# A change to a kernel

A Trainium2 kernel in raw Bass. Each change is traced through the code before it is run; then its result is given, and at the end why.

## The inputs

From the reference program:

~~~python
kernel_name = 'mk_gnn_resnorm_d2_gnn_r8_81a827'
~~~

The reference program's inputs, by name, type and shape:

~~~text
x: float32 [6250, 128]
src: int32 [100000]
dst: int32 [100000]
edge_attr_128: float32 [100000, 128]
edge_type_100: int32 [100000]
L0_gnn_fc_w: float32 [512, 128]
L0_gnn_attn: float32 [100, 4, 128]
L1_gnn_W: float32 [128, 128]
L1_gnn_b: float32 [128]
L1_gnn_a1_w: float32 [128]
L1_gnn_a1_b: float32 [1]
L1_gnn_a2_w: float32 [128]
L1_gnn_a2_b: float32 [1]
~~~

## The kernel

This version passes the check below. Parts that the changes do not touch are left out, as marked.

~~~python
from contextlib import ExitStack
import concourse.bass as bass
from concourse import mybir
ALU = mybir.AluOpType
ACT = mybir.ActivationFunctionType
AX = mybir.AxisListType
F32 = mybir.dt.float32
BF16 = mybir.dt.bfloat16
I32 = mybir.dt.int32
U16 = mybir.dt.uint16
F16 = mybir.dt.float16
P = 128
N = 6250
E = 100000
NP = P * -(-N // P)
BN = 122
BMUL, BSHIFT = 2149, 18
NS = -(-N // BN)
NX = NS * BN
# ... lines 20 to 25 stand in the diff
EP = G0 * GE
T0 = G0 * TG
HALF = T0 // 2
G1 = 8 * -(-(G0 + NS) // 8)
G1_LEAST = 8 * -(-G0 // 8)
T1 = G1 * TG
W = 64
NREL, NH = 100, 4
D4 = NH * P
SLOTS = 4
S1 = 8
LAG = 3
AHEAD = 5
HROW = P + 2
HX = P + 3
OROW = P + 1
BIG = 1.0e30
SLOPE0, SLOPE1, EPS = 0.2, 0.01, 1e-5
J = 32
# ... lines 45 to 47 left out
CH = -(-T1 // P)
TS = CH * P * P
TRASH = 2 * TS
# ... lines 51 to 57 stand in the diff
        def sem(name):
            return ctx.enter_context(nc.semaphore(name))
        def sems(name, n):
            return [sem(f"{name}{i}") for i in range(n)]
        base_dram = nc.dram_tensor("base_dram", (2, G0), I32).ap()
        table = nc.dram_tensor("sorted_edges", (TRASH + NS * J, 1), F32).ap()
        h_dram = nc.dram_tensor("h_rows", (NX, HROW), F32).ap()
        loc_dram = nc.dram_tensor("sorted_sources", (TS // GE, GE), BF16).ap()
        iota_i = sb("iota_i", [P, 2 * P], I32)
        iota_row = sb("iota_row", [P, P])
        iota_ci = sb("iota_ci", [P, 1], I32)
        iota_col = sb("iota_col", [P, 1])
        neg_col = sb("neg_col", [P, 1])
        ident = sb("ident", [P, P])
# ... lines 72 to 77 left out
        eps_col = sb("eps_col", [P, 1])
# ... lines 79 to 81 left out
        wt_sb = sb("wt_sb", [P, HX])
        b_rep = sb("b_rep", [P, HX])
        a_rep = sb("a_rep", [P, 2, P])
        a_col = sb("a_col", [P, 2])
        ab_rep = sb("ab_rep", [P, 2])
# ... lines 87 to 101 left out
        first = sb("first", [NS, 1])
# ... lines 103 to 107 left out
        tot_i = sb("tot_i", [NS, 1], I32)
        n_live = sb("n_live", [P, 1])
        more_groups = sb("more_groups", [P, 1], I32)
# ... lines 111 to 116 stand in the diff
        arena = sb("arena", [P, NS * T0 // 2])
# ... lines 118 to 123 stand in the diff
        accT = sb("accT", [P, max(NP + W, NX)])
        stats = sb("stats", [BN, NS, 6])
        mv = sb("mv", [BN, NS, 2])
# ... lines 127 to 133 stand in the diff
        rel_oh = sb("rel_oh", [NREL, 2, GE], BF16)
        xg = sb("xg", [P, SLOTS, TG, HROW])
        pks = sb("pks", [P, SLOTS, TG], I32)
# ... lines 137 to 153 left out
        dm = sb("dm", [P, 4])
# ... lines 155 to 158 left out
        ss = rank_pay[:, :, :].rearrange("p a k -> p (a k)")[:, 0:CH * P].bitcast(I32)
# ... lines 160 to 165 left out
        tab = w_flat[:, 0:2 * CH * P].rearrange("p (s k) -> p s k", s=2)
        tab_sum = e_sb[:, :, :, :].rearrange("p s u k -> p (s u k)")[:, 0:CH * P]
# ... lines 168 to 177 left out
        loc_i = y_high[:, 0:CH * P].bitcast(I32)
        loc_b = hs[:, :, :].rearrange("p a k -> p (a k)")[:, GE:GE + CH * P // 2].bitcast(BF16)
# ... lines 180 to 187 left out
        ssf = y_high[:, 0:CH * P]
        s1_rest = accT[:, 0:G1]
        both = z_flat[:, 0:CH * P].bitcast(I32)
        msg_flat = msg[:, :, :, :].rearrange("p s u k -> p (s u k)")
        blk_f, live = [msg_flat[:, j * G1:(j + 1) * G1] for j in range(2)]
# ... lines 193 to 195 left out
        before = accT[0:NS, 2 * GE:2 * GE + T0]
# ... lines 197 to 199 left out
        off = e_sb[:, 1, :, :].rearrange("p u k -> p (u k)").bitcast(F16)[:, 0:T0]
# ... lines 201 to 211 stand in the diff
        s_const = sem("s_const")
# ... lines 213 to 227 left out
        n_rs = sem("n_rs")
        fin_act = sem("fin_act")
        fin_dve = sem("fin_dve")
        s_picked = sem("s_picked")
        s_pk = sem("s_pk")
        e_in = sems("e_in", SLOTS)
        rel_in = sems("rel_in", 2)
        xg_in = sems("xg_in", SLOTS)
        sc_in = sems("sc_in", SLOTS)
# ... lines 237 to 242 left out
        r_done = sem("r_done")
# ... lines 244 to 250 stand in the diff
        pk_ready = sem("pk_ready")
# ... lines 252 to 269 left out
        meet_turn = sem("meet_turn")
# ... lines 271 to 282 stand in the diff
        h_out = sem("h_out")
# ... lines 284 to 289 left out
        g_in = sems("g_in", S1)
        i1_ready = sem("i1_ready")
        s1_ready = sem("s1_ready")
        s_loc = sem("s_loc")
        loc_out = sem("loc_out")
# ... lines 295 to 307 left out
        h_scaled = sem("h_scaled")
# ... lines 309 to 314 stand in the diff
            return eng.value_load(passes[0:1, 0:1], min_val=1, max_val=MAX_PASSES)
# ... lines 316 to 318 left out
        def meet(eng, p):
            eng.sem_inc(pass_end, 1)
            eng.wait_ge(pass_go, p + 1)
            eng.sem_inc(meet_turn, 1)
        block = ctx.enter_context(nc.Block())
        @block.sync
        def _(sp):
            sp.dma_start(src_i[:, :], src_pg).then_inc(s_load, 16)
# ... lines 327 to 334 left out
            for j, (col, bias) in enumerate(((a2, a2b), (a1, a1b))):
                sp.dma_start(a_col[:, j:j + 1], col.rearrange("(k o) -> k o", o=1)).then_inc(s_load, 16)
                sp.dma_start(ab_rep[:, j:j + 1],
                             bias.rearrange("(o k) -> o k", o=1).to_broadcast([P, 1])).then_inc(s_load, 16)
# ... lines 339 to 344 left out
            sp.wait_ge(s_fillm, 1)
# ... lines 346 to 351 stand in the diff
                    sp.wait_ge(f_done, 2 * (g - SLOTS + 1))
                sp.dma_start(e_sb[:, k % SLOTS, :, :],
                             e[bass.ds(g * P, P), :].rearrange("p (u k) -> p u k", u=TG)).then_inc(e_in[k % SLOTS], 16)
                if k >= 2 or not lead:
                    sp.wait_ge(rel_absd, g - 1)
                sp.dma_start(rel_sb[:, k % 2, :],
                             rel_g[bass.ds(g, 1), :].to_broadcast([NREL, GE])).then_inc(rel_in[k % 2], 16)
            with sp.Fori(0, pass_count(sp)) as p:
# ... lines 360 to 364 left out
                for k in range(SLOTS):
                    sp.wait_ge(sc_in[k], PASS_SC * (p + 1))
                    sp.sem_inc(sp_turn, 1)
                sp.wait_ge(pass_end, 4)
# ... lines 369 to 417 stand in the diff
            pool.iota(iota_i[:, :], pattern=[[1, 2 * P]], base=0, channel_multiplier=0).then_inc(s_iota, 1)
            pool.iota(iota_ci[:, :], pattern=[[0, 1]], base=0, channel_multiplier=1).then_inc(s_iota, 1)
            pool.wait_ge(s_filled, 16)
            def group(g, k, lead):
# ... lines 422 to 424 left out
                pool.sem_inc(pool_turn, 1)
# ... lines 426 to 437 left out
            with pool.Fori(0, pass_count(pool)) as p:
# ... lines 439 to 448 left out
                for k in range(SLOTS):
# ... lines 450 to 456 stand in the diff
                    pool.wait_ge(o_done, g - S1 + 1)
                pool.sem_inc(pool_turn, 1)
# ... lines 459 to 461 left out
            more = group_count(pool)
# ... lines 463 to 468 left out
        def _(act):
# ... lines 470 to 476 left out
            def relation(g, k, lead):
# ... lines 478 to 480 left out
                nc.scalar.activation(rel_abs[:, :], rel_sb[:, k % 2, :], ACT.Abs,
                                     bias=neg_col[0:NREL, :]).then_inc(rel_absd, 1)
# ... lines 483 to 485 left out
                nc.scalar.activation(rel_oh[:, k % 2, :], rel_abs[:, :], ACT.Relu, bias=1.0,
                                     scale=-1.0).then_inc(rel_ready, 1)
# ... lines 488 to 492 left out
            def blocks(g, k, lead):
                if k >= 2 or not lead:
                    act.wait_ge(r_done, g - 1)
                for u in range(TG):
                    ins = nc.scalar.activation(boh[:, k % 2, u, :],
# ... lines 498 to 517 left out
            with act.Fori(0, pass_count(act)) as p:
# ... lines 519 to 529 left out
                act.wait_ge(rel_ready, G0)
# ... lines 531 to 542 stand in the diff
                    act.wait_ge(g_in[k], 16 * TG + (g - k - S1) * 8)
                nc.scalar.activation(idx1[:, k, :], sd[:, bass.ds(g * TG, TG)], ACT.Copy).then_inc(i1_ready, 1)
            def block_s1(g, k, lead):
                if not lead:
                    act.wait_ge(sm_done, g - S1 + 1)
                nc.scalar.activation(mparts[:, k, 0, :], s1_parts[:, bass.ds(g, 1), :].rearrange("p o c -> p (o c)"),
                                     ACT.Copy).then_inc(s1_ready, 1)
            def penalty(g, k, lead):
# ... lines 551 to 553 left out
                nc.scalar.activation(pen[:, k % 2, :], mT[:, k % 2, :], ACT.Identity, bias=neg_big[:, :],
                                     scale=BIG).then_inc(pen_ready, 1)
            def decays(g, k, lead):
                act.wait_ge(m_ready, g + 1)
                if k >= 4 or not lead:
                    act.wait_ge(st_ready, g - 3)
                nc.scalar.activation(decay[:, k % 4:k % 4 + 1], dm[:, k % 4:k % 4 + 1], ACT.Exp).then_inc(decay_ready, 1)
# ... lines 561 to 565 left out
            def scale(g, k, lead):
                act.wait_ge(pr_ready, g + 1)
# ... lines 568 to 574 stand in the diff
                    probs(g - 1, (k - 1) % S1, lead)
                    scale(g - 1, (k - 1) % S1, lead)
                    decays(g - 1, (k - 1) % S1, lead)
            more = group_count(act)
            tail = act.snap(more + (G1_LEAST - S1))
# ... lines 580 to 594 left out
            for k in range(S1):
                if k < S1 - AHEAD:
                    idx(tail + (k + AHEAD), k + AHEAD, False)
                    block_s1(tail + (k + AHEAD), k + AHEAD, False)
                step1(tail + k, k, False, k == S1 - 1)
# ... lines 600 to 613 stand in the diff
                pe.wait_ge(s_oh, q + 1)
                for hf in range(2):
                    mm = pe.matmul(WP[hf][0:NS, 0:HALF], sel[:, NS - 1 - q:2 * NS - 1 - q],
                                   onehot[:, q, hf * HALF:(hf + 1) * HALF], start=(q == 0), stop=(q == NS - 1))
            mm.then_inc(s_cnt, 1)
            pe.wait_ge(s_pad, 1)
            pe.matmul(EPS_T[0:NS, 0:1], tri[0:NS, 0:NS], pad_f[:, :], start=True, stop=True).then_inc(s_bb, 1)
            pe.wait_ge(s_long, 1)
            pe.matmul(AP_[:, 0:NS], ones[0:NS, :], long_diag[:, :], start=True, stop=True).then_inc(s_longd, 1)
            pe.wait_ge(s_ge, 1)
            pe.wait_ge(s_passes, 1)
            pe.matmul(AP_[:, 0:G1], ones[0:NS, :], ge[:, :], start=True, stop=True).then_inc(s_bb, 1)
            pe.wait_ge(s_tb, 1)
            for q in range(NS):
                if q >= 2:
                    pe.wait_ge(s_picked, q - 1)
                for hf in range(2):
                    pe.matmul(FP[q % 2][:, hf, 0:HALF], tri_b[:, :], onehot[:, q, hf * HALF:(hf + 1) * HALF],
                              start=True, stop=False)
                    mm = pe.matmul(FP[q % 2][:, hf, 0:HALF], ident_b[:, q:q + 1].to_broadcast([P, P]),
                                   off[:, hf * HALF:(hf + 1) * HALF], start=False, stop=True)
# ... lines 635 to 640 stand in the diff
                if u == 0:
# ... lines 642 to 644 left out
                mm = pe.matmul(FP[u // 2][:, u % 2, :], e_sb[:, k, u, :], fc_sb[:, :],
                               start=True, stop=True)
                if u % 2 == 1:
                    mm.then_inc(f_done, 1)
# ... lines 649 to 652 left out
                for j in range(3):
                    mm = pe.matmul(WP[u % 2][:, :], rel_oh[:, k % 2, u * P:(u + 1) * P], at_p[:, j, :],
                                   start=(j == 0), stop=(j == 2))
                mm.then_inc(w_done, 1)
            def aggregate(g, k, lead):
# ... lines 658 to 661 left out
                for u in range(TG):
                    mm = pe.matmul(AP_[:, 0:W], msg[:, k % 2, u, :], doh[:, k % 2, u, :], start=(u == 0),
                                   stop=(u == TG - 1))
                mm.then_inc(agg_done, 1)
            def compact(g, k, lead):
# ... lines 667 to 670 left out
                for u in range(TG):
                    mm = pe.matmul(EPS_T[0:NS, 0:J], boh[:, k % 2, u, :], joh[:, k % 2, u, :],
# ... lines 673 to 682 left out
            with pe.Fori(0, pass_count(pe)) as p:
# ... lines 684 to 689 left out
                aggregate(G0 - 1, SLOTS - 1, False)
# ... lines 691 to 722 stand in the diff
            pe.wait_ge(l1_ready, 1)
            def rows(g, k, lead):
# ... lines 725 to 727 left out
                for u in range(TG):
                    mm = pe.matmul(FP[k % 2][:, 0, u * P:(u + 1) * P], hg[k][:, u, P + 1:P + 2].to_broadcast([P, P]),
                                   ident[:, :], start=True, stop=True)
                mm.then_inc(rows_done, 1)
            def back(g, k, lead):
# ... lines 733 to 736 left out
                for u in range(TG):
                    mm = pe.matmul(EPS_T[:, u * 2 * PARTS3:(u + 1) * 2 * PARTS3], mT[:, k % 2, u * P:(u + 1) * P],
                                   mparts[:, k, :, :].rearrange("p c a -> p (c a)"), start=True, stop=True)
                mm.then_inc(sm_done, 1)
            def attend(g, k, lead):
# ... lines 742 to 745 left out
                for u in range(TG):
                    mm = pe.matmul(AP_[:, 0:P + 1], spots[k % 4][:, u, :], hg[k][:, u, 0:P + 1],
# ... lines 748 to 768 left out
        def _(dve):
            v = nc.vector
            steps = [0]
            def link(ins):
                steps[0] += 1
                ins.then_inc(dve_step, 1)
                dve.wait_ge(dve_step, steps[0])
# ... lines 776 to 788 left out
            link(v.tensor_copy(iota_col[:, :], iota_ci[:, :]))
            v.tensor_scalar(neg_col[:, :], iota_col[:, :], -1.0, None, ALU.mult)
            v.tensor_scalar(trash[:, :], iota_col[0:NS, :], float(J), float(TRASH), ALU.mult, ALU.add)
# ... lines 792 to 800 stand in the diff
            v.tensor_tensor(bas_f[:, 1, :], bas_f[:, 1, :], bas_f[:, 0, :], ALU.subtract).then_inc(s_basef, 1)
            link(v.tensor_scalar(bk_i[:, :], src_i[:, :], BMUL, None, ALU.mult))
            link(v.tensor_scalar(bk_i[:, :], bk_i[:, :], BSHIFT, None, ALU.arith_shift_right))
            link(v.tensor_copy(bk_b[:, :], bk_i[:, :]))
            for q in range(NS):
                v.tensor_scalar(onehot[:, q, :], bk_b[:, :], float(q), None, ALU.is_equal).then_inc(s_oh, 1)
# ... lines 807 to 846 left out
            v.tensor_scalar(shift[:, :], passes[:, :], float(J), float(J), ALU.mult, ALU.subtract).then_inc(s_passes, 1)
            dve.wait_ge(s_passes, 1)
            link(v.scalar_tensor_tensor(first[:, :], first[:, :], shift[0:NS, 0:1], trash[:, :], ALU.add, ALU.subtract))
# ... lines 850 to 855 stand in the diff
            dve.wait_ge(s_bb, 2)
            link(v.tensor_copy(blk_f[:, :], AP_[:, 0:G1]))
            v.tensor_scalar(bg[:, :], blk_f[0:NS, :], iota_col[0:NS, 0:1], None, ALU.is_equal)
# ... lines 859 to 864 stand in the diff
            link(v.tensor_scalar(more_groups[:, :], n_live[:, :], float(S1 - 1), None, ALU.add))
            link(v.tensor_scalar(more_groups[:, :], more_groups[:, :], S1.bit_length() - 1, S1.bit_length() - 1,
                                 ALU.arith_shift_right, ALU.logical_shift_left))
            v.tensor_scalar(more_groups[:, :], more_groups[:, :], G1_LEAST, None, ALU.subtract).then_inc(s_count, 1)
            for q in range(NS):
# ... lines 870 to 872 left out
                v.copy_predicated(pos[q % 2].rearrange("p (a c) -> p a c", a=2),
                                  onehot[:, q, :].bitcast(U16).rearrange("p (a c) -> p a c", a=2),
                                  FP[q % 2][:, :, 0:HALF]).then_inc(s_picked, 1)
            dve.wait_ge(s_picked, NS)
            v.scalar_tensor_tensor(rank[:, :], pos[0], shift[:, 0:1], pos[1], ALU.subtract, ALU.add)
            dve.wait_ge(s_wa, 1)
            v.memset(wt_sb[:, P:P + 1], 0.0)
# ... lines 880 to 890 stand in the diff
                    dve.wait_ge(agg_done, g - 1)
                v.tensor_tensor(doh[:, k % 2, :, :],
                                iota_row[:, 0:W].rearrange("p (o w) -> p o w", o=1).to_broadcast([P, TG, W]),
                                dloc[:, bass.ds(g * TG, TG)].rearrange("p (u o) -> p u o", o=1)
                                .to_broadcast([P, TG, W]), ALU.is_equal).then_inc(doh_ready, 1)
            def records(g, k, lead):
                if not (lead and k < 2):
                    dve.wait_ge(r_done, g - 1)
                v.tensor_tensor(joh[:, k % 2, :, :], iota_row[:, 0:J].rearrange("p (o w) -> p o w", o=1)
                                .to_broadcast([P, TG, J]),
                                rank[:, bass.ds(g * TG, TG)].rearrange("p (u o) -> p u o", o=1)
                                .to_broadcast([P, TG, J]), ALU.is_equal).then_inc(joh_ready, 1)
# ... lines 903 to 954 left out
            with dve.Fori(0, pass_count(dve)) as p:
# ... lines 956 to 966 left out
                v.tensor_scalar(dloc[:, :], dloc[:, :], float(W), None, ALU.subtract).then_inc(win_step, 1)
                v.tensor_scalar(base_rep, base_rep, W, NP, ALU.add, ALU.min).then_inc(win_step, 1)
                dve.wait_ge(joh_ready, G0)
                dve.wait_ge(r_copied, 2 * G0)
                v.tensor_scalar(rank[:, :], rank[:, :], float(J), None, ALU.add).then_inc(win_step, 1)
                v.tensor_scalar(spot[:, :], spot[:, :], float(J), None, ALU.subtract).then_inc(win_step, 1)
                v.tensor_scalar(left[:, :], left[:, :], float(J), None, ALU.add).then_inc(win_step, 1)
                dve.wait_ge(win_step, 7 * p + 5)
                v.scalar_tensor_tensor(spot_m[:, :], left[:, :], 0.0, spot[:, :], ALU.is_gt,
                                       ALU.mult).then_inc(win_step, 1)
                dve.wait_ge(win_step, 7 * p + 6)
# ... lines 978 to 1029 stand in the diff
            v.memset(top[:, :], -BIG)
            link(v.tensor_copy(s1g[:, :], AP_[:, 0:G1]))
# ... lines 1032 to 1091 left out
            def max_rest(g, k, lead):
# ... lines 1093 to 1095 left out
                v.tensor_tensor(rest[:, :], top[:, 1:2], mparts[:, k, 1, 0:1], ALU.subtract)
                v.tensor_tensor(mparts[:, k, 1, 1:2], top[:, 1:2], mparts[:, k, 1, 0:1], ALU.subtract)
                v.tensor_tensor(dm[:, k % 4:k % 4 + 1], top_old[:, 1:2], top[:, 1:2], ALU.subtract).then_inc(max_step, 1)
# ... lines 1099 to 1130 stand in the diff
            more = group_count(dve)
            tail = dve.snap(more + (G1_LEAST - S1))
# ... lines 1133 to 1140 left out
            for j in range(LAG, 1, -1):
                update(tail + (S1 - j), S1 - j, False)
            last = (tail + (S1 - 1), S1 - 1, False)
            edge_parts(*last)
# ... lines 1145 to 1173 stand in the diff
    import concourse.bacc as bacc
# ... lines 1175 to 1181 left out
    rel_p = np.zeros(EP, np.int32)
# ... lines 1183 to 1188 stand in the diff
        "dst_g": dst_p,
        "rel_g": rel_p.reshape(G0, P, TG).transpose(0, 2, 1).reshape(G0, GE),
# ... lines 1191 to 1205 left out
~~~

## The check

Each version is built for the chip and then run in the instruction-level simulator with its race detector on. The run must end, and the outputs must be finite and agree with the reference within bounds. A version can fail by a data race, a semaphore race, a deadlock, NaN or inf, wrong values, a read of memory that it has not written, or a refusal by the build. The simulator fills memory that was never written with NaN and refuses most reads of bytes that still belong to an earlier tile.

## Change 1, to the kernel above

~~~diff
--- before.py
+++ after.py
@@ -20,6 +20,8 @@
 NLAST = N - (NS - 1) * BN
 PARTS = ((0, 112), (112, BN))
 CHUNKS = [(q, min(q + 8, NS)) for q in range(0, NS, 8)]
+HC = 4
+HCHUNKS = NS // HC
 TG = 4
 GE = TG * P
 G0 = 4 * -(-E // (4 * GE))
@@ -51,7 +53,7 @@
 MAX_PASSES = max(-(-NP // W), GE // J)
 PASS_IN = 16 * TG * G0 // SLOTS
 PASS_SC = 16 * G0 // SLOTS
-def build(nc, x, e, src_pg, dst_pg, dst_g, rel_g, fcT, attn, WT, Wn, b, a1, a1b, a2, a2b, out):
+def build(nc, x, x_t, e, src_pg, dst_pg, dst_g, rel_g, fcT, attn, WT, Wn, b, a1, a1b, a2, a2b, out):
     with ExitStack() as ctx:
         def sb(name, shape, dt=F32):
             return ctx.enter_context(nc.sbuf_tensor(name, shape, dt))
@@ -111,6 +113,12 @@
         pad_f = sb("pad_f", [NS, 1])
         end_f = sb("end_f", [NS, 1])
         blk_i = sb("blk_i", [P, G1], I32)
+        prev_i = sb("prev_i", [P, G1], I32)
+        prev_f = sb("prev_f", [P, G1])
+        den = sb("den", [BN, 1])
+        spread6 = sb("spread6", [BN, 6])
+        row_new = sb("row_new", [BN, 2, P])
+        mv_new = sb("mv_new", [BN, 2, 2])
         start_b = sb("start_b", [P, G1])
         bg = sb("bg", [NS, G1])
         s1g = sb("s1g", [P, G1])
@@ -118,6 +126,7 @@
         onehot = arena[:, :].bitcast(BF16).rearrange("p (b t) -> p b t", b=NS)
         h_end, o_end = NS * HX, NS * HX + (NS + 1) * OROW
         h_sb = arena[0:BN, 0:h_end].rearrange("p (b k) -> p b k", b=NS)
+        res = arena[0:BN, 0:NS * P].rearrange("p (b k) -> p b k", b=NS)
         o_all = arena[:, h_end:o_end]
         o_sb = arena[0:BN, h_end:o_end].rearrange("p (b k) -> p b k", b=NS + 1)
         xn = arena[0:BN, o_end:o_end + NS * P].rearrange("p (b k) -> p b k", b=NS)
@@ -127,7 +136,8 @@
         rstd = sb("rstd", [BN, NS])
         nmr = sb("nmr", [BN, NS])
         s1t = sb("s1t", [NS, P])
-        xT = sb("xT", [P, 2, P])
+        cen = sb("cen", [P, P])
+        dot = sb("dot", [P, P])
         e_sb = sb("e_sb", [P, SLOTS, TG, P])
         rel_sb = sb("rel_sb", [NREL, 2, GE], I32)
         rel_abs = sb("rel_abs", [NREL, GE])
@@ -201,11 +211,19 @@
         one_row = xg[0:NS, :, :, :].rearrange("p s u k -> p (s u k)")[:, 0:T0]
         FP = [ctx.enter_context(nc.psum_tensor(f"FP{i}", [P, 2, 512], F32)) for i in range(2)]
         WP = [ctx.enter_context(nc.psum_tensor(f"WP{i}", [P, 512], F32)) for i in range(2)]
+        def turned(q):
+            return FP[q // HC % 2][0:BN, 0, q % HC * P:(q % HC + 1) * P]
+        def h_raw(q):
+            bank = (FP[q // HC % 2][0:BN, 1, :], WP[q // HC % 2][0:BN, :])[q % HC // 2]
+            return bank[:, q % 2 * HX:(q % 2 + 1) * HX]
         EPS_T = ctx.enter_context(nc.psum_tensor("EP", [P, 512], F32))
         AP_ = ctx.enter_context(nc.psum_tensor("AP", [P, 512], F32))
         s_load = sem("s_load")
-        x_in = sems("x_in", len(CHUNKS))
-        x_zero = sem("x_zero")
+        xt_in = sem("xt_in")
+        acc_free = sem("acc_free")
+        acc_zero = sem("acc_zero")
+        s_wcen = sem("s_wcen")
+        s_wcc = sem("s_wcc")
         o_zero = sem("o_zero")
         s_iota = sem("s_iota")
         dve_step = sem("dve_step")
@@ -244,7 +262,7 @@
         r_copied = sem("r_copied")
         t_sum = sem("t_sum")
         t_turned = sem("t_turned")
-        t_read = sem("t_read")
+        act_turn = sem("act_turn")
         pool_turn = sem("pool_turn")
         sp_turn = sem("sp_turn")
         dve_turn = sem("dve_turn")
@@ -271,12 +289,17 @@
         pass_go = sem("pass_go")
         win_step = sem("win_step")
         n_tr = sem("n_tr")
-        n_add = sem("n_add")
+        m_stat = sem("m_stat")
+        m_var = sem("m_var")
+        m_std = sem("m_std")
+        m_inv = sem("m_inv")
+        m_rs = sem("m_rs")
+        t_cast = sem("t_cast")
+        s_ssf = sem("s_ssf")
+        pool_step = sem("pool_step")
         n_var = sem("n_var")
         n_std = sem("n_std")
         n_x1 = sem("n_x1")
-        n_xT = sem("n_xT")
-        n_xTc = sem("n_xTc")
         n_h = sem("n_h")
         n_hb = sem("n_hb")
         s_srt = sem("s_srt")
@@ -309,6 +332,9 @@
         o_done = sem("o_done")
         st_ready = sem("st_ready")
         s_out = sem("s_out")
+        res_step = sem("res_step")
+        res_new = sem("res_new")
+        res_kept = sem("res_kept")
         NLOADS = 14
         def pass_count(eng):
             eng.wait_ge(s_passes, 1)
@@ -346,6 +372,8 @@
             sp.dma_start(table[0:TRASH, :].rearrange("(c p r) k -> p c (r k)", p=P, r=D4),
                          zero.rearrange("p (o r) -> p o r", o=1).to_broadcast([P, TRASH // (P * D4), D4])
                          ).then_inc(s_filled, 16)
+            sp.wait_ge(acc_free, 1)
+            sp.dma_start(accT[:, 0:N], x_t).then_inc(xt_in, 16)
             sp.wait_ge(s_pk, 1)
             def group(g, k, lead):
                 if not lead:
@@ -369,49 +397,42 @@
                 for signal in (*pass_sems, pass_end):
                     sp.sem_clear(signal)
                 sp.sem_inc(pass_go, 1)
-            for c, (q0, q1) in enumerate(CHUNKS):
-                full = min(q1, NS - 1)
-                for a, b1 in PARTS:
-                    sp.dma_start(xn[a:b1, q0:full, :],
-                                 x[q0 * BN:full * BN, :].rearrange("(b p) k -> p b k", p=BN)[a:b1, :, :]
-                                 ).then_inc(x_in[c], 16)
-            sp.wait_ge(x_zero, 1)
-            sp.dma_start(xn[0:NLAST, NS - 1, :], x[(NS - 1) * BN:N, :]).then_inc(x_in[-1], 16)
             for side_of in range(2):
                 sp.dma_start(tab[:, side_of, :].rearrange("p (c r) -> p c r", r=P),
                              table[side_of * TS:(side_of + 1) * TS, :].rearrange("(c p r) k -> p c (r k)", p=P, r=P)
                              ).then_inc(s_srt, 16)
-            sp.wait_ge(s_loc, 1)
-            sp.dma_start(loc_dram.rearrange("g (u r) -> (g u) r", r=P).rearrange("(c p) r -> p c r", p=P),
-                         loc_b.rearrange("p (c r) -> p c r", r=P)).then_inc(loc_out, 16)
-            sp.wait_ge(loc_out, 16)
             def sources(g, k, lead):
                 if not lead:
                     sp.wait_ge(mT_ready, g - RSLOTS + 1)
                 sp.dma_start(loc_row[:, k % RSLOTS, :],
                              loc_dram[bass.ds(g, 1), :].to_broadcast([P, GE])).then_inc(loc_in[k % RSLOTS], 16)
+            for c in range(HCHUNKS):
+                sp.wait_ge(n_hb, HC * (c + 1))
+                for a, b1 in PARTS:
+                    sp.dma_start(h_dram.rearrange("(b p) k -> p b k", p=BN)[a:b1, HC * c:HC * (c + 1), :],
+                                 h_sb[a:b1, HC * c:HC * (c + 1), 0:HROW]).then_inc(h_out, 16)
+                if c == HCHUNKS // 2:
+                    sp.wait_ge(s_loc, 1)
+                    sp.dma_start(loc_dram.rearrange("g (u r) -> (g u) r", r=P).rearrange("(c p) r -> p c r", p=P),
+                                 loc_b.rearrange("p (c r) -> p c r", r=P)).then_inc(loc_out, 16)
+            sp.wait_ge(loc_out, 16)
             for k in range(RSLOTS):
                 sources(k, k, True)
-            for q0, q1 in CHUNKS:
-                sp.wait_ge(n_hb, q1)
-                for a, b1 in PARTS:
-                    sp.dma_start(h_dram.rearrange("(b p) k -> p b k", p=BN)[a:b1, q0:q1, :],
-                                 h_sb[a:b1, q0:q1, 0:HROW]).then_inc(h_out, 16)
             more = group_count(sp)
             for k in range(RSLOTS, S1):
                 sources(k, k, False)
             with sp.Fori(S1, sp.snap(more + (G1_LEAST - S1 + 1)), S1) as i:
                 for k in range(S1):
                     sources(i + k, k, False)
-            sp.wait_ge(h_out, 32 * len(CHUNKS))
+            sp.wait_ge(h_out, 32 * HCHUNKS)
             for q0, q1 in CHUNKS:
                 full = min(q1, NS - 1)
                 sp.wait_ge(fin_act, q1 // 2)
                 sp.wait_ge(fin_dve, q1 // 2)
                 for a, b1 in PARTS:
                     sp.dma_start(out[q0 * BN:full * BN, :].rearrange("(b p) k -> p b k", p=BN)[a:b1, :, :],
-                                 xn[a:b1, q0:full, :]).then_inc(s_out, 16)
-            sp.dma_start(out[(NS - 1) * BN:N, :], xn[0:NLAST, NS - 1, :]).then_inc(s_out, 16)
+                                 res[a:b1, q0:full, :]).then_inc(s_out, 16)
+            sp.dma_start(out[(NS - 1) * BN:N, :], res[0:NLAST, NS - 1, :]).then_inc(s_out, 16)
             sp.wait_ge(s_out, 16 * (2 * len(CHUNKS) + 1))
         @block.gpsimd
         def _(pool):
@@ -450,7 +471,7 @@
                     pool.wait_ge(xg_in[k], PASS_IN * (p + 1))
                 meet(pool, p)
             pool.memset(o_all, 0.0).then_inc(o_zero, 1)
-            pool.wait_ge(h_out, 32 * len(CHUNKS))
+            pool.wait_ge(h_out, 32 * HCHUNKS)
             def group1(g, k, lead):
                 pool.wait_ge(i1_ready, g + 1)
                 if not lead:
@@ -531,12 +552,20 @@
                 act.wait_ge(w_copied, TG * G0)
                 act.wait_ge(r_copied, 2 * G0)
                 meet(act, p)
-            act.wait_ge(n_var, 1)
-            nc.scalar.activation(rstd[:, :], mv[:, :, 1], ACT.Sqrt, bias=eps_col[0:BN, :]).then_inc(n_std, 1)
-            act.wait_ge(n_rs, 1)
-            for q in range(NS):
-                nc.scalar.activation(xn[:, q, :], xn[:, q, :], ACT.Identity, bias=nmr[:, q:q + 1],
-                                     scale=rstd[:, q:q + 1]).then_inc(n_x1, 1)
+            for c in range(HCHUNKS + 1):
+                if c < HCHUNKS:
+                    run = slice(HC * c, HC * (c + 1))
+                    act.wait_ge(m_var, c + 1)
+                    nc.scalar.activation(rstd[:, run], mv[:, run, 1], ACT.Sqrt, bias=eps_col[0:BN, :]).then_inc(m_std, 1)
+                if c:
+                    act.wait_ge(m_rs, c)
+                    for q in range(HC * (c - 1), HC * c):
+                        nc.scalar.activation(xn[:, q, :], turned(q), ACT.Identity, bias=nmr[:, q:q + 1],
+                                             scale=rstd[:, q:q + 1]).then_inc(n_x1, 1)
+                if c == HCHUNKS // 2:
+                    act.wait_ge(t_turned, 1)
+                    nc.scalar.activation(both[:, 0:4 * P], EPS_T[:, :], ACT.Copy)
+                    nc.scalar.activation(both[:, 4 * P:CH * P], AP_[:, 0:(CH - 4) * P], ACT.Copy).then_inc(t_cast, 1)
             act.wait_ge(s_dec, 1)
             def idx(g, k, lead):
                 if not lead:
@@ -568,7 +597,19 @@
                 for u in range(TG):
                     nc.scalar.activation(hg[k][:, u, 0:P + 1], hg[k][:, u, 0:P + 1], ACT.Identity, bias=0.0,
                                          scale=pr[:, k % 2, u:u + 1]).then_inc(h_scaled, 1)
+            def keep(g, s, first=False):
+                b = act.value_load(prev_i[0:1, bass.ds(g, 1)], min_val=0, max_val=NS - 1)
+                act.wait_ge(res_new, g + 1)
+                if not first:
+                    act.wait_ge(res_kept, 2 * g)
+                act.sem_inc(act_turn, 1)
+                nc.scalar.activation(res[:, bass.ds(b, 1), :].rearrange("p o k -> p (o k)"), row_new[:, s, :],
+                                     ACT.Copy).then_inc(res_kept, 1)
+                nc.scalar.activation(mv[:, bass.ds(b, 1), :].rearrange("p o k -> p (o k)"), mv_new[:, s, :],
+                                     ACT.Copy).then_inc(res_kept, 1)
             def step1(g, k, lead, last=False):
+                if not (lead and k <= LAG):
+                    keep(g - LAG - 1, (k - LAG - 1) % 2, lead and k == LAG + 1)
                 if not last:
                     penalty(g + 1, (k + 1) % S1, lead and k < S1 - 1)
                 if not (lead and k == 0):
@@ -600,14 +641,14 @@
             probs(tail + (S1 - 1), S1 - 1, False)
             scale(tail + (S1 - 1), S1 - 1, False)
             decays(tail + (S1 - 1), S1 - 1, False)
-            for c, (q0, q1) in enumerate(CHUNKS):
-                run = slice(q0, q1)
-                act.wait_ge(n_var, c + 2)
-                nc.scalar.activation(rstd[:, run], mv[:, run, 1], ACT.Sqrt, bias=eps_col[0:BN, :]).then_inc(n_std, 1)
-                act.wait_ge(n_rs, c + 2)
-                for q in range(q0, q1, 2):
-                    nc.scalar.activation(xn[:, q, :], xn[:, q, :], ACT.Identity, bias=nmr[:, q:q + 1],
-                                         scale=rstd[:, q:q + 1]).then_inc(fin_act, 1)
+            for j in range(LAG + 1, 0, -1):
+                keep(tail + (S1 - j), (S1 - j) % 2)
+            act.wait_ge(n_var, 1)
+            nc.scalar.activation(rstd[:, :], mv[:, :, 1], ACT.Sqrt, bias=eps_col[0:BN, :]).then_inc(n_std, 1)
+            act.wait_ge(n_rs, 1)
+            for q in range(0, NS, 2):
+                nc.scalar.activation(res[:, q, :], res[:, q, :], ACT.Identity, bias=nmr[:, q:q + 1],
+                                     scale=rstd[:, q:q + 1]).then_inc(fin_act, 1)
         @block.tensor
         def _(pe):
             for q in range(NS):
@@ -635,6 +676,8 @@
                 mm.then_inc(s_rank, 1)
             pe.matmul(WP[0][:, 0:2], w_out[:, :], a_col[:, :], start=True, stop=True).then_inc(s_wa, 1)
             pe.wait_ge(s_wac, 1)
+            pe.matmul(WP[1][:, 0:HX], cen[:, :], wt_sb[:, :], start=True, stop=True).then_inc(s_wcen, 1)
+            pe.wait_ge(s_wcc, 1)
             pe.wait_ge(s_const, 2)
             def products(g, k, lead, u):
                 pair = 2 * g + u // 2
@@ -691,32 +734,26 @@
                 pe.wait_ge(agg_done, G0)
                 pe.wait_ge(acc_done, G0)
                 meet(pe, p)
-            for q in range(NS):
-                if q >= 4:
-                    pe.wait_ge(n_add, q - 3)
-                pe.transpose(FP[q // 2 % 2][0:BN, q % 2, 0:P], accT[:, q * BN:(q + 1) * BN],
-                             ident[:, :]).then_inc(n_tr, 1)
-            pe.wait_ge(t_sum, 1)
-            for c in range(CH):
-                mm = pe.transpose((EPS_T, AP_)[c // 4][:, c % 4 * P:(c % 4 + 1) * P], tab_sum[:, c * P:(c + 1) * P],
-                                  ident[:, :])
-            mm.then_inc(t_turned, 1)
-            pe.wait_ge(n_add, NS)
-            for q in range(NS + 1):
-                if q < NS:
-                    pe.wait_ge(n_x1, q + 1)
-                    if q >= 2:
-                        pe.wait_ge(n_xTc, q - 1)
-                    pe.transpose(WP[q % 2][:, 0:BN], xn[:, q, :], ident[0:BN, 0:BN]).then_inc(n_xT, 1)
-                if q:
-                    j = q - 1
-                    pe.wait_ge(n_xTc, j + 1)
-                    if j >= 4:
-                        pe.wait_ge(n_hb, j - 3)
-                    pe.matmul(FP[j // 2 % 2][0:BN, j % 2, 0:HX], xT[:, j % 2, 0:BN], wt_sb[:, :], start=True,
-                              stop=True).then_inc(n_h, 1)
+            for c in range(HCHUNKS):
+                blocks = range(HC * c, HC * (c + 1))
+                if c >= 2:
+                    pe.wait_ge(n_x1, HC * (c - 1))
+                for q in blocks:
+                    mm = pe.transpose(turned(q), accT[:, q * BN:(q + 1) * BN], ident[:, :])
+                mm.then_inc(n_tr, 1)
+                if c >= 2:
+                    pe.wait_ge(n_hb, HC * (c - 1))
+                for q in blocks:
+                    mm = pe.matmul(h_raw(q), accT[:, q * BN:(q + 1) * BN], wt_sb[:, :], start=True, stop=True)
+                mm.then_inc(n_h, 1)
+                if c == HCHUNKS // 2 - 2:
+                    pe.wait_ge(t_sum, 1)
+                    for u in range(CH):
+                        mm = pe.transpose((EPS_T, AP_)[u // 4][:, u % 4 * P:(u % 4 + 1) * P],
+                                          tab_sum[:, u * P:(u + 1) * P], ident[:, :])
+                    mm.then_inc(t_turned, 1)
             pe.wait_ge(n_hb, NS)
-            pe.wait_ge(t_read, 1)
+            pe.wait_ge(t_cast, 1)
             pe.transpose(EPS_T[0:NS, 0:BN], h_sb[:, :, HX - 1], ident[0:BN, 0:BN]).then_inc(n_s1t, 1)
             pe.wait_ge(n_s1c, 1)
             pe.matmul(AP_[:, 0:G1], s1t[:, :], bg[:, :], start=True, stop=True).then_inc(n_s1g, 1)
@@ -792,9 +829,11 @@
             link(v.tensor_scalar(blk_odd[:, :], iota_ci[0:NS, :], 1, None, ALU.bitwise_and))
             v.tensor_scalar(side[:, :], blk_odd[:, :], float(TS), None, ALU.mult)
             v.tensor_scalar(ident[:, :], iota_row[:, :], iota_col[:, 0:1], None, ALU.is_equal)
+            v.tensor_scalar(cen[:, :], iota_row[:, :], iota_col[:, 0:1], None, ALU.is_equal)
             v.tensor_scalar(ident_b[:, :], iota_row[:, :], iota_col[:, 0:1], None, ALU.is_equal)
             v.tensor_scalar(tri[:, :], iota_row[:, :], iota_col[:, 0:1], None, ALU.is_gt)
             link(v.tensor_scalar(tri_b[:, :], iota_row[:, :], iota_col[:, 0:1], None, ALU.is_gt))
+            v.tensor_scalar(cen[:, :], cen[:, :], 1.0 / P, None, ALU.subtract)
             dve.wait_ge(s_load, 16 * NLOADS)
             v.tensor_reduce(bas_f[:, 1, :], dst_win[:, :, :], AX.X, ALU.max)
             link(v.tensor_reduce(bas_f[:, 0, :], dst_win[:, :, :], AX.X, ALU.min))
@@ -850,6 +889,8 @@
             v.tensor_scalar(spot[:, :], before_v[:, :, 0], first[:, 0:1], None, ALU.add)
             link(v.tensor_scalar(left[:, :], left[:, :], shift[0:NS, 0:1], None, ALU.subtract))
             link(v.scalar_tensor_tensor(spot_m[:, :], left[:, :], 0.0, spot[:, :], ALU.is_gt, ALU.mult))
+            dve.sem_inc(acc_free, 1)
+            v.memset(accT[:, N:], 0.0).then_inc(acc_zero, 1)
             v.tensor_scalar(spot_i[:, :], spot_m[:, :], trash[:, 0:1], None, ALU.add)
             link(v.tensor_scalar(ge[:, :], iota_i[0:NS, 0:G1], float(GE), None, ALU.mult))
             v.tensor_scalar(ge[:, :], ge[:, :], end_f[:, 0:1], None, ALU.is_ge).then_inc(s_ge, 1)
@@ -859,6 +900,8 @@
             link(v.memset(start_b[:, 0:1], 1.0))
             link(v.tensor_tensor(start_b[:, 1:G1], blk_f[:, 1:G1], blk_f[:, 0:G1 - 1], ALU.not_equal))
             v.tensor_scalar(start_b[:, :], start_b[:, :], -2.0 * BIG, BIG, ALU.mult, ALU.add)
+            link(v.tensor_scalar(prev_f[:, :], blk_f[:, :], 1.0, 0.0, ALU.subtract, ALU.max))
+            v.tensor_scalar(prev_i[:, :], prev_f[:, :], float(NS - 1), None, ALU.min)
             v.tensor_scalar(blk_i[:, :], blk_f[:, :], float(OROW), None, ALU.mult).then_inc(s_blk, 1)
             link(v.tensor_scalar(live[:, :], blk_f[:, :], float(NS), None, ALU.is_lt))
             link(v.tensor_reduce(n_live[:, :], live[:, :], AX.X, ALU.add))
@@ -880,11 +923,15 @@
             v.memset(b_rep[:, P:P + 1], 1.0)
             v.tensor_copy(wt_sb[:, P + 1:HX], WP[0][:, 0:2]).then_inc(s_wac, 1)
             for j in range(2):
-                link(v.tensor_tensor_reduce(xT[:, 0, :], b_rep[:, 0:P], a_rep[:, j, :], 1.0, 0.0, ALU.mult, ALU.add,
+                link(v.tensor_tensor_reduce(dot[:, :], b_rep[:, 0:P], a_rep[:, j, :], 1.0, 0.0, ALU.mult, ALU.add,
                                             dm[:, j:j + 1]))
-            v.tensor_tensor(b_rep[:, P + 1:HX], dm[:, 0:2], ab_rep[:, :], ALU.add)
+            link(v.tensor_tensor(b_rep[:, P + 1:HX], dm[:, 0:2], ab_rep[:, :], ALU.add))
+            dve.wait_ge(s_wcen, 1)
+            link(v.tensor_copy(wt_sb[:, :], WP[1][:, 0:HX]))
+            dve.sem_inc(s_wcc, 1)
             dve.wait_ge(s_filled, 16)
-            link(v.memset(accT[:, :], 0.0))
+            dve.wait_ge(acc_zero, 1)
+            dve.wait_ge(xt_in, 16)
             dve.sem_inc(s_pk, 1)
             def window(g, k, lead):
                 if k >= 2 or not lead:
@@ -978,52 +1025,42 @@
                 v.tensor_scalar(spot_i[:, :], spot_m[:, :], trash[:, 0:1], None, ALU.add).then_inc(win_step, 1)
                 dve.wait_ge(win_step, 7 * p + 7)
                 meet(dve, p)
-            v.memset(xn[:, NS - 1, :], 0.0).then_inc(x_zero, 1)
-            def moments(first, end):
-                for q in range(first, end):
-                    ins = v.bn_stats(stats[:, q, :], xn[:, q, :])
-                link(ins)
-                for q in range(first, end):
-                    ins = v.bn_aggr(mv[:, q, :], stats[:, q, :])
-                ins.then_inc(n_var, 1)
-            def rates(n, run):
-                dve.wait_ge(n_std, n)
-                link(v.reciprocal(rstd[:, run], rstd[:, run]))
-                v.scalar_tensor_tensor(nmr[:, run], mv[:, run, 0], -1.0, rstd[:, run], ALU.mult,
-                                       ALU.mult).then_inc(n_rs, 1)
-            for c, (q0, q1) in enumerate(CHUNKS):
-                dve.wait_ge(x_in[c], 48 if q1 == NS else 32)
-                for q in range(q0, q1):
-                    dve.wait_ge(n_tr, q + 1)
-                    v.tensor_tensor(xn[:, q, :], xn[:, q, :], FP[q // 2 % 2][0:BN, q % 2, 0:P],
-                                    ALU.add).then_inc(n_add, 1)
-            dve.wait_ge(s_srt, 32)
-            v.tensor_tensor(tab_sum, tab[:, 0, :], tab[:, 1, :], ALU.add).then_inc(t_sum, 1)
-            dve.wait_ge(n_add, NS)
-            moments(0, NS)
-            rates(1, slice(0, NS))
-            dve.wait_ge(t_sum, 1)
-            link(v.tensor_copy(loc_i, tab_sum))
-            link(v.tensor_scalar(loc_i, loc_i, 255, P - 1, ALU.bitwise_and, ALU.bitwise_xor))
-            v.tensor_copy(loc_b, loc_i).then_inc(s_loc, 1)
-            for q in range(NS + 1):
-                if q < NS:
-                    dve.wait_ge(n_xT, q + 1)
-                    if q >= 2:
-                        dve.wait_ge(n_h, q - 1)
-                    v.tensor_copy(xT[:, q % 2, 0:BN], WP[q % 2][:, 0:BN]).then_inc(n_xTc, 1)
-                if q:
-                    j = q - 1
-                    dve.wait_ge(n_h, j + 1)
-                    v.tensor_tensor(h_sb[:, j, :], FP[j // 2 % 2][0:BN, j % 2, 0:HX], b_rep[0:BN, :],
-                                    ALU.add).then_inc(n_hb, 1)
-            dve.wait_ge(t_turned, 1)
-            v.tensor_copy(both[:, 0:4 * P], EPS_T[:, :])
-            v.tensor_copy(both[:, 4 * P:CH * P], AP_[:, 0:(CH - 4) * P]).then_inc(t_read, 1)
-            dve.wait_ge(t_read, 1)
+            for c in range(HCHUNKS + 1):
+                new, old = range(HC * c, HC * (c + 1)), range(HC * (c - 1), HC * c)
+                run = slice(HC * (c - 1), HC * c)
+                if c < HCHUNKS:
+                    dve.wait_ge(n_tr, c + 1)
+                    for q in new:
+                        ins = v.bn_stats(stats[:, q, :], turned(q))
+                    ins.then_inc(m_stat, 1)
+                if c:
+                    dve.wait_ge(m_std, c)
+                    v.reciprocal(rstd[:, run], rstd[:, run]).then_inc(m_inv, 1)
+                if c < HCHUNKS:
+                    dve.wait_ge(m_stat, c + 1)
+                    for q in new:
+                        ins = v.bn_aggr(mv[:, q, :], stats[:, q, :])
+                    ins.then_inc(m_var, 1)
+                if c:
+                    dve.wait_ge(m_inv, c)
+                    v.scalar_tensor_tensor(nmr[:, run], mv[:, run, 0], -1.0, rstd[:, run], ALU.mult,
+                                           ALU.mult).then_inc(m_rs, 1)
+                    dve.wait_ge(n_h, c)
+                    for q in old:
+                        v.scalar_tensor_tensor(h_sb[:, q, :], h_raw(q), rstd[:, q:q + 1], b_rep[0:BN, :], ALU.mult,
+                                               ALU.add).then_inc(n_hb, 1)
+                if c == HCHUNKS // 2 - 2:
+                    dve.wait_ge(s_srt, 32)
+                    v.tensor_tensor(tab_sum, tab[:, 0, :], tab[:, 1, :], ALU.add).then_inc(t_sum, 1)
+                    dve.wait_ge(t_sum, 1)
+                    link(v.tensor_copy(loc_i, tab_sum))
+                    link(v.tensor_scalar(loc_i, loc_i, 255, P - 1, ALU.bitwise_and, ALU.bitwise_xor))
+                    v.tensor_copy(loc_b, loc_i).then_inc(s_loc, 1)
+            dve.wait_ge(t_cast, 1)
             v.tensor_scalar(sd, both, 8, None, ALU.arith_shift_right).then_inc(s_dec, 1)
             link(v.tensor_scalar(ss, both, 255, P - 1, ALU.bitwise_and, ALU.bitwise_xor))
-            v.tensor_copy(ssf, ss)
+            dve.wait_ge(s_loc, 1)
+            v.tensor_copy(ssf, ss).then_inc(s_ssf, 1)
             dve.wait_ge(n_s1t, 1)
             v.tensor_copy(s1t[:, 0:BN], EPS_T[0:NS, 0:BN]).then_inc(n_s1c, 1)
             dve.wait_ge(n_s1g, 1)
@@ -1099,32 +1136,75 @@
             def max_out(g, k, lead):
                 dve.wait_ge(max_step, 4 * g + 4)
                 v.tensor_tensor(mparts[:, k, 1, 2:3], rest[:, :], mparts[:, k, 1, 1:2], ALU.subtract).then_inc(m_ready, 1)
+            dve.wait_ge(s_ssf, 1)
             def spread(g, k, lead):
                 if k >= 4 or not lead:
                     dve.wait_ge(o_done, g - 3)
                 v.tensor_tensor(spots[k % 4], iota_row[:, :].rearrange("p (o w) -> p o w", o=1).to_broadcast([P, TG, P]),
                                 ssf[:, bass.ds(g * TG, TG)].rearrange("p (u o) -> p u o", o=1)
                                 .to_broadcast([P, TG, P]), ALU.is_equal).then_inc(spots_ready, 1)
+            def res_floor(g):
+                b = dve.value_load(prev_i[0:1, bass.ds(g, 1)], min_val=0, max_val=NS - 1)
+                dve.wait_ge(st_ready, g + 1)
+                v.tensor_scalar(den[:, :], o_sb[:, bass.ds(b, 1), P:P + 1].rearrange("p o k -> p (o k)"), 1.0e-30, None,
+                                ALU.max).then_inc(res_step, 1)
+                return b
+            def res_inverse(g):
+                dve.wait_ge(res_step, 4 * g + 1)
+                v.reciprocal(den[:, :], den[:, :]).then_inc(res_step, 1)
+            def res_sum(g, b, s, lead):
+                dve.wait_ge(res_step, 4 * g + 2)
+                if not lead:
+                    dve.wait_ge(res_kept, 2 * (g - 1))
+                v.scalar_tensor_tensor(row_new[:, s, :],
+                                       o_sb[:, bass.ds(b, 1), 0:P].rearrange("p o k -> p (o k)"), den[:, 0:1],
+                                       xn[:, bass.ds(b, 1), :].rearrange("p o k -> p (o k)"), ALU.mult,
+                                       ALU.add).then_inc(res_step, 1)
+            def res_stats(g, s):
+                dve.wait_ge(res_step, 4 * g + 3)
+                dve.sem_inc(dve_turn, 1)
+                v.bn_stats(spread6[:, :], row_new[:, s, :]).then_inc(res_step, 1)
+            def res_moments(g, s):
+                dve.wait_ge(res_step, 4 * g + 4)
+                dve.sem_inc(dve_turn, 1)
+                v.bn_aggr(mv_new[:, s, :], spread6[:, :]).then_inc(res_new, 1)
+            def result(g, s):
+                b = res_floor(g)
+                res_inverse(g)
+                res_sum(g, b, s, False)
+                res_stats(g, s)
+                res_moments(g, s)
             def step1(g, k, lead, last=False):
                 prev = None if lead and k == 0 else (g - 1, (k - 1) % S1, lead)
-                if not (lead and k < LAG):
+                done = None if lead and k < LAG else g - LAG
+                if done is not None:
                     update(g - LAG, (k - LAG) % S1, lead)
                 max_old(g, k, lead)
                 maximum(g, k, lead)
+                if done is not None:
+                    b = res_floor(done)
                 if prev:
                     edge_parts(*prev)
                 max_raw(g, k, lead)
+                if done is not None:
+                    res_inverse(done)
                 if prev:
                     edge_sum(*prev)
                 max_lrelu(g, k, lead)
+                if done is not None:
+                    res_sum(done, b, (k - LAG) % 2, lead and k < LAG + 2)
                 if prev:
                     edge_lrelu(*prev)
                 max_rest(g, k, lead)
                 if prev:
                     edge_shift(*prev)
+                if done is not None:
+                    res_stats(done, (k - LAG) % 2)
                 max_out(g, k, lead)
                 if not last:
                     members(g + 1, (k + 1) % S1, lead and k < S1 - 1)
+                if done is not None:
+                    res_moments(done, (k - LAG) % 2)
                 spread(g, k, lead)
             dve.wait_ge(o_zero, 1)
             dve.wait_ge(s_blk, 1)
@@ -1145,29 +1225,25 @@
             edge_sum(*last)
             edge_lrelu(*last)
             edge_shift(*last)
+            for j in range(LAG, 1, -1):
+                result(tail + (S1 - j), (S1 - j) % 2)
             update(*last)
-            def average(q0, q1):
-                run = slice(q0, q1)
-                link(v.tensor_scalar(rstd[:, run], o_sb[:, run, P], 1.0e-30, None, ALU.max))
-                link(v.reciprocal(rstd[:, run], rstd[:, run]))
-                for q in range(q0, q1):
-                    ins = v.scalar_tensor_tensor(xn[:, q, :], o_sb[:, q, 0:P], rstd[:, q:q + 1], xn[:, q, :],
-                                                 ALU.mult, ALU.add)
-                link(ins)
-                moments(q0, q1)
-            def normalise(c):
-                q0, q1 = CHUNKS[c]
-                rates(c + 2, slice(q0, q1))
-                dve.wait_ge(n_rs, c + 2)
-                for q in range(q0 + 1, q1, 2):
-                    v.tensor_scalar(xn[:, q, :], xn[:, q, :], rstd[:, q:q + 1], nmr[:, q:q + 1], ALU.mult,
-                                    ALU.add).then_inc(fin_dve, 1)
+            result(tail + (S1 - 1), (S1 - 1) % 2)
             dve.wait_ge(st_ready, dve.snap(more + G1_LEAST))
-            average(*CHUNKS[0])
-            for c in range(1, len(CHUNKS)):
-                average(*CHUNKS[c])
-                normalise(c - 1)
-            normalise(len(CHUNKS) - 1)
+            dve.wait_ge(res_kept, dve.snap(2 * (more + G1_LEAST)))
+            link(v.tensor_scalar(den[:, :], o_sb[:, NS - 1, P:P + 1], 1.0e-30, None, ALU.max))
+            link(v.reciprocal(den[:, :], den[:, :]))
+            link(v.scalar_tensor_tensor(res[:, NS - 1, :], o_sb[:, NS - 1, 0:P], den[:, 0:1], xn[:, NS - 1, :],
+                                        ALU.mult, ALU.add))
+            link(v.bn_stats(spread6[:, :], res[:, NS - 1, :]))
+            v.bn_aggr(mv[:, NS - 1, :], spread6[:, :]).then_inc(n_var, 1)
+            dve.wait_ge(n_std, 1)
+            link(v.reciprocal(rstd[:, :], rstd[:, :]))
+            v.scalar_tensor_tensor(nmr[:, :], mv[:, :, 0], -1.0, rstd[:, :], ALU.mult, ALU.mult).then_inc(n_rs, 1)
+            dve.wait_ge(n_rs, 1)
+            for q in range(1, NS, 2):
+                v.tensor_scalar(res[:, q, :], res[:, q, :], rstd[:, q:q + 1], nmr[:, q:q + 1], ALU.mult,
+                                ALU.add).then_inc(fin_dve, 1)
 def kernel(x, src, dst, edge_attr_128, edge_type_100, L0_gnn_fc_w, L0_gnn_attn, L1_gnn_W, L1_gnn_b, L1_gnn_a1_w,
            L1_gnn_a1_b, L1_gnn_a2_w, L1_gnn_a2_b):
     import numpy as np
@@ -1183,6 +1259,7 @@
     rel_p[:E] = edge_type_100
     arrays = {
         "x": np.asarray(x),
+        "x_t": np.asarray(x).T,
         "e": e.reshape(G0, P, TG, P).transpose(0, 3, 2, 1).reshape(G0 * P, GE),
         "src_pg": src_p.reshape(G0, P, TG).transpose(1, 0, 2).reshape(P, T0),
         "dst_pg": dst_p.reshape(G0, P, TG).transpose(1, 0, 2).reshape(P, T0),
~~~

### Trace

1. Hunks in order.
   - Constants: HC=4, HCHUNKS=52//4=13.
   - `build` gains `x_t`.
   - New SBUF: prev_i, prev_f, den, spread6, row_new, mv_new, cen, dot. xT goes. `res` is a view of arena.
   - PSUM views `turned` and `h_raw` over FP and WP. Semaphores are swapped.
   - SP: x_t goes into accT early; the x loads go; h_dram stores are per 4 blocks; output comes from res.
   - Pool: a new h_out count.
   - ACT: normalises straight from PSUM, casts `both`, adds `keep`, and has a new tail.
   - PE: centring matmul, chunked transposes and h matmuls.
   - DVE: cen, acc_free, prev_i, the centred wt_sb, a chunk pipeline, per-group results, a new tail.
   - Host: array "x_t".

2. Sizes. NS=52, NX=6344, accT width max(6272+64, 6344)=6344. T0=784, so arena has 20384 columns. h_end=6812, o_end=6812+53·129=13649, and xn ends at 20305. `res` covers 0..6656, inside h_sb. The SBUF growth is 992+992+4+24+1024+16+512+512-1024=3052 bytes per partition; the total cannot be formed. Seven x_in and five other semaphores go and seventeen come, a small net growth.

3. accT start. Who writes all 6344 columns before the passes? `sp.dma_start(accT[:, 0:N], x_t)` covers 0..6249 and `v.memset(accT[:, N:], 0.0)` covers 6250..6343; they are disjoint. DVE waits acc_zero and xt_in 16 before `s_pk`. The scratch `before` (columns 1024..1807) is last visibly used through before_v in `spot`, before the linked spot_m and `sem_inc(acc_free, 1)`. Users of accT scratch in left-out lines cannot be checked; this stays a small risk. SP stalls at acc_free only after the loads and the table fill, and no printed DVE wait before it needs anything SP issues later.

4. Centring. cen = ident, made complete by the linked tri_b, then minus 1/128, which is symmetric. PE waits s_wac, which follows both wt_sb column writes. It writes WP[1][:, 0:131]; DVE waits s_wcen, copies back with a link, and incs s_wcc, which PE awaits. Is the math right? (x-mean)·W·rstd equals x·(I-1/P)W·rstd. Column P stays 0, and b_rep adds 1. `h_raw*rstd + b_rep` matches the old h, attention columns included.

5. PSUM in the chunk pipeline. Chunk c uses FP[c%2] bank 0 for four 128-wide transposes (512 columns), and FP[c%2] bank 1 and WP[c%2] for two 131-wide products each (262 columns). Each product is one start/stop matmul, so the second one's cleared bits lose no data, as the Trainium skill's PSUM page says that first_mm clears bits and not data.
   - c=0 and 1: no waits; meet has closed the pass users.
   - c=2: n_x1≥4, so ACT has read chunk 0. DVE bn_stats of chunk 0 came before m_rs, which ACT awaited. n_hb≥4 frees the product banks.
   - c=12: n_x1≥44 and n_hb≥44 cover chunk 10, the same parity.
   DVE on chunk c and ACT on chunk c-1 read different tensors. No two engines meet in one bank.

6. Does it cycle? PE c=2 needs ACT chunk 0, which needs m_rs 1 from DVE iteration 1, which needs n_tr 2 (PE c=1) and m_std 1. PE c=4 issues n_tr 5 and n_h 5 and then waits t_sum. DVE iteration 4 needs n_tr 5, m_std 4, n_h 4 and s_srt 32, then gives t_sum. ACT c=6 waits t_turned, already issued by PE at c=4. SP c=6 waits s_loc, given in DVE iteration 4. The last DVE iteration, 13, needs m_std 13 and n_h 13, both given. It runs through.

7. `both` is now cast by ACT from EPS_T and AP_ (f32 PSUM to int32 SBUF, legal for that engine; integer values). PE waits t_cast before its next write to EPS_T, and DVE waits t_cast before sd and ss. loc_i and ssf share y_high: both are written by DVE, with s_loc between them, but does the loc DMA read them? It reads loc_b, in hs. `s_ssf` is awaited before spread.

8. FP bank 0 after the pipeline: PE does not wait for n_x1 52. Can `rows` overwrite turned(48..51) while ACT reads? rows consumes hg, a gather issued after `pool.wait_ge(i1_ready, g + 1)`. ACT incs i1_ready after all xn activations in its FIFO, so it is ordered, taking rows to wait for its gather in the left-out head.

9. res over h_sb. Readers of h_sb are the h_out DMAs and the n_s1t transpose. DMAs: 13·2·16=416 and Pool waits 32·13=416 before any gather. keep(0) awaits res_new 1, after st_ready, attend and the gather. The transpose is awaited by DVE through n_s1t. Both are finished.

10. Which block does group g finish? prev_i = min(max(blk-1, 0), 51). Groups are in block order, so at a group of block b, block b-1 is complete; block 0 is written partially and rewritten when b=1. Dead groups have blk=52, giving 51. The value stays in the loads' range 0..51. prev_f is linked before prev_i; s_blk follows prev_i. ACT's load comes after DVE has gone through whole passes.

11. Slots. DVE at g=3 makes result 0 in slot 0, at g=4 result 1 in slot 1 (no wait), at g=5 result 2, waiting res_kept≥2: keep(0) has copied both row and mv. ACT at g=4 does keep(0) without a self wait, at g=5 keep(1) with res_kept≥2. S1=8 is even, so parity holds over iterations. res_step goes 4g+1, +2, +3 and +4 waits against one inc by floor, inverse, sum and stats; it balances. The reuse of den and spread6 is by the same engine behind completed waits.

12. Cycle in the steady state? ACT step g waits result g-4, made in DVE step g-1. That step needs penalty(g-1) from ACT step g-2, and decay(g-4) and scale(g-4) from step g-3. edge_* of g-2 needs nothing from ACT step g. No cycle.

13. Tail. The last step1 at tail+7 keeps tail+3; then j=4..1 keeps tail+4..tail+7. DVE results: tail+4 in the last step, tail+5 and tail+6 after edge_shift, then update and tail+7. Result tail+6 waits keep(tail+4), which ACT reaches after probs(tail+7), and DVE already gave that its edge_shift. DVE then waits res_kept for 2·(all groups), redoes block 51, and incs n_var. ACT Sqrt, reciprocal and nmr follow; 26 even blocks go on ACT and 26 odd on DVE. SP waits q1//2 of each, up to 26.

14. xn read in res_sum: ACT wrote it before its i1_ready and pen_ready chain, which DVE's update needs. Rows past N come from zeroed (or padding) columns, with eps keeping rstd finite. den has the 1e-30 floor.

15. Weighing. Nothing printed fails. The riskiest new access is the early x_t DMA over scratch in accT, closed by the linked spot_m before `dve.sem_inc(acc_free, 1)` as far as lines show; next is res over h_sb, closed by `pool.wait_ge(h_out, 32 * HCHUNKS)`. The remaining doubt is hidden aliases and the space total. The forecast is a pass.

Verdict before the run: it passes the check (chance of passing: 77 in 100).

### Result

The version passed the check.

## Why change 1 passed

A near version failed with a data race:

~~~text
RaceCondition: Single-core race (core 0)
WRITE(arena) without proper synchronization with prior op WRITE(arena) which is Activation instruction #4896, but this WRITE is only synchronized with Activation instructions through #4890.
Prior Instruction I-2912 : ACT Activation out=[dt.float32@arena_set:R[Activation_tmp_2910][[20384, 122], [1, 128]]] in=[dt.float32@row_new_set:[[256, 122], [1, 128]], 0, 1, 0] func=ActivationFunctionType.Copy  update:S[res_kept]++1
[cut]
~~~

From that version to this one:

~~~diff
--- before.py
+++ after.py
@@ -598,7 +598,9 @@
                     nc.scalar.activation(hg[k][:, u, 0:P + 1], hg[k][:, u, 0:P + 1], ACT.Identity, bias=0.0,
                                          scale=pr[:, k % 2, u:u + 1]).then_inc(h_scaled, 1)
-            def keep(g, s):
+            def keep(g, s, first=False):
                 b = act.value_load(prev_i[0:1, bass.ds(g, 1)], min_val=0, max_val=NS - 1)
                 act.wait_ge(res_new, g + 1)
+                if not first:
+                    act.wait_ge(res_kept, 2 * g)
                 act.sem_inc(act_turn, 1)
                 nc.scalar.activation(res[:, bass.ds(b, 1), :].rearrange("p o k -> p (o k)"), row_new[:, s, :],
@@ -608,5 +610,5 @@
             def step1(g, k, lead, last=False):
                 if not (lead and k <= LAG):
-                    keep(g - LAG - 1, (k - LAG - 1) % 2)
+                    keep(g - LAG - 1, (k - LAG - 1) % 2, lead and k == LAG + 1)
                 if not last:
                     penalty(g + 1, (k + 1) % S1, lead and k < S1 - 1)
~~~

`keep` copies a result into `res` at row `prev_i`. Consecutive groups of one block share that row, so keep(g) and keep(g-1) can write the same bytes with two ACT instructions. This is where the change could most easily have broken.

The handshake with DVE falls one group short. keep(g) waits `res_new` g+1. The DVE chain behind it waited only `dve.wait_ge(res_kept, 2 * (g - 1))`, which proves keeps 0 to g-2. `act.wait_ge(res_kept, 2 * g)` adds keep(g-1), since each keep increments twice. keep(0) has no earlier keep and skips it through `first`.

The near version lacks exactly this wait. Its message names a prior ACT Activation from `row_new` into `arena` with `update:S[res_kept]++1`, while the later write was "only synchronized with Activation instructions through #4890", not #4896. The later instruction is cut. The printed DVE writes to `res` and the final ACT pass come behind a wait for all of `res_kept`, so among the printed writers of `res` only the next keep's copy fits.

The rule follows from the message and the one-wait repair together: the checker wants a completed wait or an explicit drain even between overlapping writes of one engine when that engine is ScalarE. The Trainium skill's PSUM page calls ScalarE's queue strict FIFO, but states nothing on overlapping writes left without a wait. Whether the near version would harm a chip is not run.

The trace in hindsight. The forecast was right. Step 11 came nearest: "keep(1) with res_kept≥2" recounts correctly as 2·1, and the DVE wait for result 2 is also 2. It never says why ACT waits on its own semaphore, though step 10 had noted that block 0 is "rewritten". Nobody reading it learns that same-row copies need a completed wait or an explicit drain between them. Step 15 ranked the early accT load and `res` over `h_sb` as riskiest instead. Steps 3, 8 and 14 leaned on left-out lines or chains. The pass settles, for the simulator, hidden accT users, the `rows` order and the space total.

To carry over. When one engine copies successive results to a row chosen at run time, check that each copy waits for the completion of the previous one. Count what the handshake with the other engine proves: here it stopped at group g-2.
